# A change to a kernel

A Trainium2 kernel in raw Bass. Each change is traced through the code before it is run; then its result is given, and at the end why.

## The inputs

From the reference program:

~~~python
kernel_name = 'mk_dlrm_tower_d1_rec_r8_a82cc0'
~~~

The reference program's inputs, by name, type and shape:

~~~text
r_dense_features: float32 [2048, 128]
ids: int32 [2048, 26]
tbl_0: float32 [1000, 128]
tbl_1: float32 [1000, 128]
tbl_2: float32 [12500, 128]
tbl_3: float32 [1250, 128]
tbl_4: float32 [125000, 128]
tbl_5: float32 [1250, 128]
tbl_6: float32 [1250, 128]
tbl_7: float32 [1000, 128]
tbl_8: float32 [12500, 128]
tbl_9: float32 [1000, 128]
tbl_10: float32 [12500, 128]
tbl_11: float32 [1000, 128]
tbl_12: float32 [12500, 128]
tbl_13: float32 [1000, 128]
tbl_14: float32 [1000, 128]
tbl_15: float32 [12500, 128]
tbl_16: float32 [1000, 128]
tbl_17: float32 [12500, 128]
tbl_18: float32 [1000, 128]
tbl_19: float32 [1000, 128]
tbl_20: float32 [12500, 128]
tbl_21: float32 [1250, 128]
tbl_22: float32 [12500, 128]
tbl_23: float32 [1000, 128]
tbl_24: float32 [1000, 128]
tbl_25: float32 [1000, 128]
W_top1: float32 [607, 512]
b_top1: float32 [512]
W_top2: float32 [512, 256]
b_top2: float32 [256]
W_top3: float32 [256, 1]
~~~

## The kernel

This version passes the check below.

~~~python
from contextlib import ExitStack
import concourse.bass as bass
from concourse import mybir
F32 = mybir.dt.float32
F32R = mybir.dt.float32r
I32 = mybir.dt.int32
U32 = mybir.dt.uint32
ALU = mybir.AluOpType
ACT = mybir.ActivationFunctionType
P = 128
BATCH = 2048
D = 128
NF = 26
GROUP = 256
NGROUP = BATCH // GROUP
TILES = GROUP // P
NJ, NP = 4, 64
NQ = NP // TILES
SLOTS = NF + 1
ROWS = NJ * SLOTS - 1
VOCAB = [1000, 1000, 12500, 1250, 125000, 1250, 1250, 1000, 12500, 1000, 12500, 1000, 12500,
         1000, 1000, 12500, 1000, 12500, 1000, 1000, 12500, 1250, 12500, 1000, 1000, 1000]
NX = 7
SMALL = 1000
VC = 8
VP = SMALL // VC
PICKED = [f for f in range(NF) if VOCAB[f] == SMALL][:NX]
GATHERED = [f for f in range(NF) if f not in PICKED]
NG = len(GATHERED)
ORDER = GATHERED + PICKED
NPAIR = NF * (NF + 1) // 2
PCH = [(c, min(P, NPAIR - c)) for c in range(0, NPAIR, P)]
OFF = [s * NF - s * (s - 1) // 2 for s in range(NF)]
H1, H2 = 512, 256
M1, M2 = H1 // P, H2 // P
RING = 3
STAGE = 3
HALF = (NX + 1) // 2
TRUNS = [(s, min(4, NG + 1 - s)) for s in range(0, NG + 1, 4)]
TUNITS = [(t, s, n) for t in range(TILES) for s, n in TRUNS]
GUNITS = NP // 4
GTUNITS = [list(range(f, min(f + 4, NF))) for f in range(0, NF, 4)]
PICK_UNITS = [list(range(k, min(k + 2, NX))) for k in range(0, NX, 2)]
FILL = {"G": [0], "L1X": [], "GT": [1, 2], "ZT": [3, 4], "L1": [5], "L2": [6]}
NT = len(TRUNS)
T_FILL = {"L1": range(NT // 2), "L2": range(NT // 2, NT)}
PROLOGUE_T = [range(0), range(0), range(0, 2), range(2, 3), range(3, 4), range(4, NT), range(0)]
LATE = 5
MIDDLE = 2
E0, E1, G0, G1, T0, T1, H0, H1B = range(8)
BANK = {("PICK", u): (E0, E1)[u % 2] for u in range(len(PICK_UNITS))}
BANK |= {("T", u): (T0, T1, G0, G1)[u % 4] for u in range(NT)}
BANK |= {("G", u): (T0, T1, G0, G1)[u % 4] for u in range(GUNITS)}
BANK |= {("T", u): (E0, E1, H0, H1B)[(u - NT) % 4] for u in range(NT, 2 * NT)}
BANK |= {("GT", u): (T0, T1, G0, G1)[u % 4] for u in range(len(GTUNITS))}
BANK |= {("ZT", 0): G1, ("ZT", 1): T0, ("L1", 0): H0, ("L1", 1): H1B, ("L2", 0): H0, ("L2", 1): H1B, ("L3", 0): H0}
USES = list(BANK)
AHEAD = (GUNITS // TILES - 2, GUNITS // TILES - 2)
BEFORE = {use: sum(BANK[o] == BANK[use] for o in USES[:n]) for n, use in enumerate(USES)}
PER_GROUP = [sum(BANK[o] == b for o in USES) for b in range(8)]
FULL_BEFORE = {use: sum(BANK[o] == BANK[use] and o[0] != "PICK" for o in USES[:n]) for n, use in enumerate(USES)}
FULL_PER_GROUP = [sum(BANK[o] == b and o[0] != "PICK" for o in USES) for b in range(8)]
def gram_steps(units):
    steps = []
    for u in units:
        steps += [(v, j) for v, j in ((u, 3), (u - 1, 1), (u, 2), (u - 1, 0)) if v in units]
    return steps + [(units[-1], 1), (units[-1], 0)]
GRAM_STEPS = [gram_steps(range(n)) + gram_steps(range(n, GUNITS)) for n in AHEAD]
def build(nc, dense, idx, rows, gathered_tables, picked_tables, w1p, w1a, w1b, b1, w2, b2, w3,
          ident_in, vid_in, y):
    with ExitStack() as ctx:
        def sb(name, shape, dt=F32):
            return ctx.enter_context(nc.sbuf_tensor(name, shape, dt))
        def sem(name):
            return ctx.enter_context(nc.semaphore(name))
        idx_sb = [sb(f"idx{h}", [P, TILES, NG], U32) for h in (0, 1)]
        dense_sb = [sb(f"dense{h}", [P, TILES, D]) for h in (0, 1)]
        rows_sb = [sb(f"rows{q}", [P, HALF, GROUP], I32) for q in (0, 1)]
        E = sb("E", [P, 2 * TILES, NG, D])
        ET = sb("ET", [P, NP, NJ, SLOTS])
        shared = sb("shared", [P, max(STAGE * VC * D, NP * NF + BATCH)])
        raw = shared[:, 0:STAGE * VC * D].rearrange("p (n m) -> p n m", n=STAGE)
        G = shared[0:ROWS, 0:NP * NF].rearrange("q (p f) -> q p f", p=NP)
        Z = shared[0:NP, NP * NF:NP * NF + NJ * NPAIR].rearrange("p (j m) -> p j m", j=NJ)
        y_row = shared[NP:NP + 1, NP * NF:NP * NF + BATCH]
        table_hi = sb("table_hi", [P, NX, VC * D], F32R)
        table_lo = sb("table_lo", [P, NX, VC * D], F32R)
        onehot = sb("onehot", [P, RING, VC, GROUP], F32R)
        zT_hi = sb("zT_hi", [P, len(PCH), GROUP], F32R)
        zT_lo = sb("zT_lo", [P, len(PCH), GROUP], F32R)
        xT_hi = sb("xT_hi", [P, GROUP], F32R)
        xT_lo = sb("xT_lo", [P, GROUP], F32R)
        h1T = sb("h1T", [P, M1, GROUP])
        h2T = sb("h2T", [P, M2, GROUP])
        ident = sb("ident", [P, P])
        vid = sb("vid", [P, VC])
        w1p_hi = sb("w1p_hi", [P, len(PCH), H1], F32R)
        w1p_lo = sb("w1p_lo", [P, len(PCH), H1], F32R)
        w1d_hi = sb("w1d_hi", [P, H1], F32R)
        w1d_lo = sb("w1d_lo", [P, H1], F32R)
        w1_raw = E[:, 2 * TILES - 1, :, :].rearrange("p a b -> p (a b)")
        w1p_raw = w1_raw[:, 0:len(PCH) * H1].rearrange("p (c m) -> p c m", c=len(PCH))
        w1a_raw = w1_raw[:, 3 * H1:4 * H1]
        w1b_raw = h1T[:, 0:2, :].rearrange("p a b -> p (a b)")
        w2_sb = sb("w2_sb", [P, M1, H2])
        w3_sb = sb("w3_sb", [P, M2])
        b1_sb = sb("b1_sb", [P, M1])
        b2_sb = sb("b2_sb", [P, M2])
        bank = [ctx.enter_context(nc.psum_tensor(f"bank_{n}", [P, 512], F32))
                for n in ("E0", "E1", "G0", "G1", "T0", "T1", "H0", "H1")]
        consts_loaded = sem("consts_loaded")
        weights_loaded = sem("weights_loaded")
        w1_loaded = sem("w1_loaded")
        idx_loaded = [sem(f"idx_loaded{h}") for h in (0, 1)]
        dense_loaded = [sem(f"dense_loaded{h}") for h in (0, 1)]
        rows_loaded = [sem(f"rows_loaded{q}") for q in (0, 1)]
        raw_loaded = [sem(f"raw_loaded{n}") for n in range(STAGE)]
        gathered = [[sem(f"gathered{n}_{k}") for k in range(len(TRUNS))] for n in range(2 * TILES)]
        hi_ready = sem("hi_ready")
        lo_ready = sem("lo_ready")
        w1d_sum = sem("w1d_sum")
        w1_hi_ready = sem("w1_hi_ready")
        w1_ready = sem("w1_ready")
        z_hi_ready = sem("z_hi_ready")
        x_lo_ready = sem("x_lo_ready")
        onehot_ready = sem("onehot_ready")
        onehot_used = sem("onehot_used")
        bank_full = [sem(f"bank_full{b}") for b in range(8)]
        bank_empty = [sem(f"bank_empty{b}") for b in range(8)]
        pe_turns = sem("pe_turns")
        pool_turns = sem("pool_turns")
        block_copied = sem("block_copied")
        y_ready = sem("y_ready")
        y_stored = sem("y_stored")
        block = ctx.enter_context(nc.Block())
        def wait_empty(eng, use, i, h):
            b = BANK[use]
            eng.wait_ge(bank_empty[b], i * (2 * PER_GROUP[b]) + (h * PER_GROUP[b] + BEFORE[use] + 1))
        def wait_copied(eng, uses, i, h):
            for use in {BANK[u]: u for u in uses}.values():
                b = BANK[use]
                eng.wait_ge(bank_empty[b], i * (2 * PER_GROUP[b]) + (h * PER_GROUP[b] + BEFORE[use] + 2))
        def wait_full(eng, use, i, h):
            b = BANK[use]
            n = FULL_PER_GROUP[b]
            eng.wait_ge(bank_full[b], i * (2 * n) + (h * n + FULL_BEFORE[use] + 1))
        def picked(i, h, k):
            return i * (2 * NX) + (h * NX + k + 1)
        def blocks_until(h, step):
            return sum(j > 0 for _, j in GRAM_STEPS[h][:GRAM_STEPS[h].index(step) + 1])
        def group_no(i, h):
            return i * 2 + h
        def et_slots(tile, s, n):
            return ET[:, NQ * tile:NQ * (tile + 1), :, s:s + n].rearrange("d q j f -> d f j q")
        @block.sync
        def _(sync):
            def load_gather_inputs(i, h):
                g = group_no(i, h)
                sync.dma_start(idx_sb[h][:, :, :],
                               idx[bass.ds(g * TILES, TILES), :, :].rearrange("t p f -> p t f")
                               ).then_inc(idx_loaded[h], 16)
                sync.dma_start(dense_sb[h][:, :, :],
                               dense[bass.ds(g * TILES, TILES), :, :].rearrange("t p d -> p t d")
                               ).then_inc(dense_loaded[h], 16)
            def load_rows(i, h, first=False):
                for q in (0, 1):
                    tables = range(q * HALF, min((q + 1) * HALF, NX))
                    if not first:
                        sync.wait_ge(onehot_ready, picked(i, h - 1, tables[-1]))
                    src = rows[:, tables[0]:tables[-1] + 1, bass.ds(group_no(i, h) * GROUP, GROUP)]
                    sync.dma_start(rows_sb[q][:, 0:len(tables), :], src.to_broadcast([P, len(tables), GROUP])
                                   ).then_inc(rows_loaded[q], 16)
            def load_raw(n):
                if n >= STAGE:
                    sync.wait_ge(lo_ready, n - STAGE + 1)
                src = picked_tables[n].rearrange("(p c) d -> p (c d)", c=VC)
                for a, b in ((0, 112), (112, VP)):
                    sync.dma_start(raw[a:b, n % STAGE, :], src[a:b, :]).then_inc(raw_loaded[n % STAGE], 16)
            load_gather_inputs(0, 0)
            load_raw(0)
            load_rows(0, 0, first=True)
            load_raw(1)
            load_raw(2)
            load_gather_inputs(0, 1)
            for n in range(3, NX):
                load_raw(n)
            load_rows(0, 1)
            with sync.Fori(1, NGROUP // 2) as i:
                for h in (0, 1):
                    wait_full(sync, ("T", len(TUNITS) - 1), i - 1, h)
                    load_gather_inputs(i, h)
                    load_rows(i, h)
            sync.wait_ge(y_ready, 1)
            sync.dma_start(y.rearrange("(a s) -> a s", a=1), y_row).then_inc(y_stored, 16)
            sync.wait_ge(y_stored, 16)
        @block.gpsimd
        def _(pool):
            with pool.Fori(0, NGROUP // 2) as i:
                for h in (0, 1):
                    pool.wait_ge(idx_loaded[h], i * 16 + 16)
                    pool.sem_inc(pool_turns, 1)
                    for t in range(TILES):
                        if (h, t) == (1, TILES - 1):
                            pool.wait_ge(w1_ready, 1)
                        for run, (s, n) in enumerate(TRUNS):
                            for table in range(max(s, 1) - 1, s + n - 1):
                                pool.indirect_dma_start(
                                    out=E[:, h * TILES + t, table, :], out_offset=None,
                                    in_=gathered_tables[table],
                                    in_offset=bass.IndirectOffsetOnAxis(ap=idx_sb[h][:, t, table:table + 1], axis=0),
                                ).then_inc(gathered[h * TILES + t][run], 16)
        @block.tensor
        def _(pe):
            def pick(k, i, h, first=False):
                use = ("PICK", k // 2)
                pe.wait_ge(onehot_ready, picked(i, h, k))
                if k % 2 == 0 and not first:
                    wait_empty(pe, use, i, h)
                for c in range(VC):
                    for part in (table_hi, table_lo):
                        last = nc.tensor.matmul(
                            bank[BANK[use]][:, (k % 2) * GROUP:(k % 2 + 1) * GROUP],
                            part[0:VP, k, c * D:(c + 1) * D], onehot[0:VP, k % RING, c, :],
                            start=(c == 0 and part is table_hi), stop=(c == VC - 1 and part is table_lo))
                last.then_inc(onehot_used, 1)
            def fill(stage, i, h, more):
                if more:
                    for k in FILL[stage]:
                        pick(k, i, h + 1)
                    transpose_rows(T_FILL.get(stage, ()), i, h + 1)
            def transpose_rows(units, i, h):
                i, h = (i + 1, 0) if h == 2 else (i, h)
                for u in units:
                    t, s, n = TUNITS[u]
                    if s == 0:
                        pe.wait_ge(dense_loaded[h], i * 16 + 16)
                    tables = n - (s == 0)
                    pe.wait_ge(gathered[h * TILES + t][s // 4], i * (16 * tables) + 16 * tables)
                    wait_empty(pe, ("T", u), i, h)
                    b = BANK["T", u]
                    for k in range(n):
                        src = dense_sb[h][:, t, :] if s + k == 0 else E[:, h * TILES + t, s + k - 1, :]
                        last = nc.tensor.transpose(bank[b][:, k * P:(k + 1) * P], src, ident[:, :])
                    last.then_inc(bank_full[b], 1)
            def gram(units, i, h):
                for u in units:
                    t, first = divmod(u, GUNITS // TILES)
                    if u == 0:
                        wait_copied(pe, [("PICK", n) for n in range(len(PICK_UNITS))], i, h)
                    if first == 0:
                        wait_copied(pe, [("T", n) for n, unit in enumerate(TUNITS) if unit[0] == t], i, h)
                    b = BANK["G", u]
                    wait_empty(pe, ("G", u), i, h)
                    for k in range(4):
                        p = 4 * u + k
                        last = nc.tensor.matmul(
                            bank[b][0:ROWS, k * NJ * NF:(k + 1) * NJ * NF].rearrange("m (j f) -> m j f", j=NJ),
                            ET[:, p, :, :].rearrange("d j s -> d (j s)")[:, 1:], ET[:, p, :, 0:NF],
                            start=True, stop=True)
                    last.then_inc(bank_full[b], 1)
            def l1_out(m):
                return bank[BANK["L1", m // 2]][:, (m % 2) * GROUP:(m % 2 + 1) * GROUP]
            def group(i, h, more=True):
                gram(range(AHEAD[h]), i, h)
                transpose_rows(range(NT, 2 * NT), i, h)
                gram(range(AHEAD[h], GUNITS), i, h)
                fill("G", i, h, more)
                pe.wait_ge(weights_loaded, 16 * 4)
                pe.wait_ge(w1_ready, 1)
                pe.wait_ge(x_lo_ready, i * 2 + (h + 1))
                for u in (0, 1):
                    wait_empty(pe, ("L1", u), i, h)
                    for m in (2 * u, 2 * u + 1):
                        for n, (w, x) in enumerate(((w1d_hi, xT_hi), (w1d_hi, xT_lo), (w1d_lo, xT_hi))):
                            nc.tensor.matmul(l1_out(m), w[:, m * P:(m + 1) * P], x[:, :],
                                             start=(m % 2 == 0 and n == 0), stop=False)
                fill("L1X", i, h, more)
                wait_copied(pe, [("G", u) for u in range(GUNITS)], i, h)
                for u, slots in enumerate(GTUNITS):
                    b = BANK["GT", u]
                    wait_empty(pe, ("GT", u), i, h)
                    pe.sem_inc(pe_turns, 1)
                    for k, s in enumerate(slots):
                        last = nc.tensor.transpose(bank[b][0:NP, k * NJ * SLOTS:k * NJ * SLOTS + ROWS],
                                                   G[:, :, s], ident[0:ROWS, 0:ROWS])
                    last.then_inc(bank_full[b], 1)
                fill("GT", i, h, more)
                wait_copied(pe, [("GT", u) for u in range(len(GTUNITS))], i, h)
                pe.sem_inc(pe_turns, 1)
                for u, chunks in ((0, (0, 1)), (1, (2,))):
                    b = BANK["ZT", u]
                    for c in chunks:
                        c0, n = PCH[c]
                        for j in range(NJ):
                            col = (c - chunks[0]) * GROUP + j * NP
                            last = nc.tensor.transpose(bank[b][0:n, col:col + NP],
                                                       Z[:, j, c0:c0 + n], ident[0:NP, 0:NP])
                    last.then_inc(bank_full[b], 1)
                fill("ZT", i, h, more)
                pe.wait_ge(z_hi_ready, i * 4 + (2 * h + 1))
                for m in range(M1):
                    cols = slice(m * P, (m + 1) * P)
                    for c, (c0, n) in enumerate(PCH):
                        if (m, c) == (0, 2):
                            pe.wait_ge(z_hi_ready, i * 4 + (2 * h + 2))
                        for w in (w1p_hi, w1p_lo):
                            nc.tensor.matmul(l1_out(m), w[0:n, c, cols], zT_hi[0:n, c, :], start=False, stop=False)
                    if m == 0:
                        wait_copied(pe, [("ZT", 0), ("ZT", 1)], i, h)
                    for c, (c0, n) in enumerate(PCH):
                        last = nc.tensor.matmul(l1_out(m), w1p_hi[0:n, c, cols], zT_lo[0:n, c, :], start=False,
                                                stop=(m % 2 == 1 and c == len(PCH) - 1))
                    if m % 2:
                        last.then_inc(bank_full[BANK["L1", m // 2]], 1)
                fill("L1", i, h, more)
                for u in range(M2):
                    b = BANK["L2", u]
                    for c in range(M1):
                        if u == 0 and c % 2 == 0:
                            wait_copied(pe, [("L1", c // 2)], i, h)
                        last = nc.tensor.matmul(bank[b][:, 0:GROUP], w2_sb[:, c, u * P:(u + 1) * P], h1T[:, c, :],
                                                start=(c == 0), stop=(c == M1 - 1))
                    last.then_inc(bank_full[b], 1)
                fill("L2", i, h, more)
                b = BANK["L3", 0]
                for c in range(M2):
                    wait_copied(pe, [("L2", c)], i, h)
                    last = nc.tensor.matmul(bank[b][0:1, 0:GROUP], w3_sb[:, c:c + 1], h2T[:, c, :],
                                            start=(c == 0), stop=(c == M2 - 1))
                last.then_inc(bank_full[b], 1)
            for k in range(NX):
                pe.wait_ge(lo_ready, k + 1)
                pick(k, 0, 0, first=(k // 2 < 2))
                if k == 0:
                    pe.wait_ge(consts_loaded, 16 * 2)
                transpose_rows(PROLOGUE_T[k], 0, 0)
            with pe.Fori(0, NGROUP // 2 - 1) as i:
                group(i, 0)
                group(i, 1)
            group(NGROUP // 2 - 1, 0)
            group(NGROUP // 2 - 1, 1, more=False)
        @block.scalar
        def _(act):
            def copy_rows(units, i, h):
                i, h = (i + 1, 0) if h == 2 else (i, h)
                for u in units:
                    if TUNITS[u][1] // 4 % 2:
                        continue
                    t, s, n = TUNITS[u]
                    b = BANK["T", u]
                    wait_full(act, ("T", u), i, h)
                    if s == 0:
                        nc.scalar.activation(xT_hi[:, :].rearrange("d (j t q) -> d j t q", j=NJ, t=TILES)[:, :, t, :],
                                             bank[b][:, 0:P].rearrange("d (j q) -> d j q", j=NJ), ACT.Copy)
                    nc.scalar.activation(et_slots(t, s, n),
                                         bank[b][:, 0:n * P].rearrange("d (f j q) -> d f j q", f=n, j=NJ),
                                         ACT.Copy).then_inc(bank_empty[b], 1)
            def copy_picked(unit, i, h):
                ks = PICK_UNITS[unit]
                b = BANK["PICK", unit]
                act.wait_ge(onehot_used, picked(i, h, ks[-1]))
                s, n = NG + 1 + ks[0], len(ks)
                nc.scalar.activation(ET[:, :, :, s:s + n].rearrange("d p j f -> d f j p"),
                                     bank[b][:, 0:n * GROUP].rearrange("d (f j p) -> d f j p", f=n, j=NJ),
                                     ACT.Copy).then_inc(bank_empty[b], 1)
            def fill(stage, i, h, more):
                if more:
                    for unit, ks in enumerate(PICK_UNITS):
                        if ks[-1] in FILL[stage]:
                            copy_picked(unit, i, h + 1)
                    copy_rows(T_FILL.get(stage, ()), i, h + 1)
            def copy_gram(units, i, h):
                for u, j in gram_steps(units):
                    b = BANK["G", u]
                    rows = SLOTS * j + NF
                    src = bank[b][0:rows, 0:4 * NJ * NF].rearrange("m (k j f) -> m k j f", k=4, j=NJ)
                    if j == NJ - 1:
                        wait_full(act, ("G", u), i, h)
                    else:
                        act.wait_ge(block_copied, i * (2 * (NJ - 1) * GUNITS)
                                    + (h * (NJ - 1) * GUNITS + blocks_until(h, (u, j + 1))))
                    nc.scalar.activation(G[0:rows, 4 * u:4 * u + 4, :], src[:, :, j, :],
                                         ACT.Copy).then_inc(block_copied if j else bank_empty[b], 1)
            def group(i, h, more=True):
                copy_gram(range(AHEAD[h]), i, h)
                copy_rows(range(NT, 2 * NT), i, h)
                copy_gram(range(AHEAD[h], GUNITS), i, h)
                fill("G", i, h, more)
                fill("L1X", i, h, more)
                for u, slots in enumerate(GTUNITS):
                    b = BANK["GT", u]
                    wait_full(act, ("GT", u), i, h)
                    for k, s in enumerate(slots):
                        src = bank[b][0:NP, k * NJ * SLOTS:(k + 1) * NJ * SLOTS].rearrange("p (j f) -> p j f", j=NJ)
                        last = nc.scalar.activation(Z[:, :, OFF[s]:OFF[s] + NF - s], src[:, :, s:NF], ACT.Copy)
                    last.then_inc(bank_empty[b], 1)
                fill("GT", i, h, more)
                wait_full(act, ("ZT", 0), i, h)
                nc.scalar.activation(zT_hi[:, 0:2, :], bank[BANK["ZT", 0]][:, :].rearrange("m (c s) -> m c s", c=2),
                                     ACT.Copy).then_inc(z_hi_ready, 1)
                wait_full(act, ("ZT", 1), i, h)
                n = PCH[2][1]
                nc.scalar.activation(zT_hi[0:n, 2, :], bank[BANK["ZT", 1]][0:n, 0:GROUP], ACT.Copy
                                     ).then_inc(z_hi_ready, 1)
                fill("ZT", i, h, more)
                b = BANK["L1", 0]
                wait_full(act, ("L1", 0), i, h)
                for m in (0, 1):
                    last = nc.scalar.activation(h1T[:, m, :], bank[b][:, m * GROUP:(m + 1) * GROUP], ACT.Relu,
                                                bias=b1_sb[:, m:m + 1])
                last.then_inc(bank_empty[b], 1)
                fill("L1", i, h, more)
                b = BANK["L2", 0]
                wait_full(act, ("L2", 0), i, h)
                nc.scalar.activation(h2T[:, 0, :], bank[b][:, 0:GROUP], ACT.Relu,
                                     bias=b2_sb[:, 0:1]).then_inc(bank_empty[b], 1)
                fill("L2", i, h, more)
                b = BANK["L3", 0]
                wait_full(act, ("L3", 0), i, h)
                out = y_row[:, bass.ds(group_no(i, h) * GROUP, GROUP)]
                nc.scalar.activation(out.rearrange("a (t j q) -> a j t q", t=TILES, j=NJ),
                                     bank[b][0:1, 0:GROUP].rearrange("a (j t q) -> a j t q", j=NJ, t=TILES),
                                     ACT.Copy).then_inc(bank_empty[b], 1)
            act.dma_start(vid[:, :], vid_in).then_inc(consts_loaded, 16)
            act.dma_start(ident[:, :], ident_in).then_inc(consts_loaded, 16)
            for b in range(8):
                act.sem_inc(bank_empty[b], 1)
            act.dma_start(b1_sb[:, :], b1).then_inc(weights_loaded, 16)
            act.dma_start(b2_sb[:, :], b2).then_inc(weights_loaded, 16)
            act.dma_start(w3_sb[:, :], w3).then_inc(weights_loaded, 16)
            for n in range(NX):
                act.wait_ge(raw_loaded[n % STAGE], 32 * (n // STAGE + 1))
                nc.scalar.activation(table_hi[0:VP, n, :], raw[0:VP, n % STAGE, :], ACT.Copy).then_inc(hi_ready, 1)
                if n == 1:
                    act.dma_start(w1p_raw[:, 0:2, :], w1p[0:2 * P, :].rearrange("(c p) m -> p c m", p=P)
                                  ).then_inc(w1_loaded, 16)
                    act.dma_start(w1p_raw[0:PCH[2][1], 2, :], w1p[2 * P:NPAIR, :]).then_inc(w1_loaded, 16)
                    act.dma_start(w1a_raw, w1a).then_inc(w1_loaded, 16)
                    act.dma_start(w1b_raw, w1b).then_inc(w1_loaded, 16)
                    act.dma_start(w2_sb[:, :, :], w2.rearrange("(c p) m -> p c m", p=P)).then_inc(weights_loaded, 16)
                if n == NX - 2:
                    act.wait_ge(w1_loaded, 16 * 4)
                    nc.scalar.activation(w1p_hi[:, 0:2, :], w1p_raw[:, 0:2, :], ACT.Copy).then_inc(w1_hi_ready, 1)
                    nc.scalar.activation(w1p_hi[0:PCH[2][1], 2, :], w1p_raw[0:PCH[2][1], 2, :], ACT.Copy
                                         ).then_inc(w1_hi_ready, 1)
                for unit, ks in enumerate(PICK_UNITS):
                    if ks[-1] == n - 1:
                        copy_picked(unit, 0, 0)
                if n > 0:
                    copy_rows(PROLOGUE_T[n - 1], 0, 0)
            copy_picked(len(PICK_UNITS) - 1, 0, 0)
            copy_rows(PROLOGUE_T[NX - 1], 0, 0)
            act.wait_ge(w1d_sum, 1)
            nc.scalar.activation(w1d_hi[:, :], w1a_raw, ACT.Copy).then_inc(w1_hi_ready, 1)
            with act.Fori(0, NGROUP // 2 - 1) as i:
                group(i, 0)
                group(i, 1)
            group(NGROUP // 2 - 1, 0)
            group(NGROUP // 2 - 1, 1, more=False)
            wait_copied(act, [("L3", 0)], NGROUP // 2 - 1, 1)
            act.sem_inc(y_ready, 1)
        @block.vector
        def _(dve):
            def make_onehot(k, i, h, first=False):
                q = k // HALF
                if k % HALF == 0:
                    dve.wait_ge(rows_loaded[q], i * 32 + 16 * (h + 1))
                if k >= RING:
                    dve.wait_ge(onehot_used, picked(i, h, k - RING))
                elif not first:
                    dve.wait_ge(onehot_used, picked(i, h - 1, k + RING if k + RING < NX else k))
                for c in range(VC):
                    last = nc.vector.tensor_scalar(onehot[0:VP, k % RING, c, :], rows_sb[q][0:VP, k % HALF, :],
                                                   vid[0:VP, c:c + 1], None, op0=ALU.is_equal)
                last.then_inc(onehot_ready, 1)
            def copy_rows(units, i, h):
                i, h = (i + 1, 0) if h == 2 else (i, h)
                for u in units:
                    if TUNITS[u][1] // 4 % 2 == 0:
                        continue
                    t, s, n = TUNITS[u]
                    b = BANK["T", u]
                    wait_full(dve, ("T", u), i, h)
                    nc.vector.tensor_copy(et_slots(t, s, n),
                                          bank[b][:, 0:n * P].rearrange("d (f j q) -> d f j q", f=n, j=NJ)
                                          ).then_inc(bank_empty[b], 1)
            def group(i, h, more=True):
                if more:
                    for k in range(MIDDLE):
                        make_onehot(k, i, h + 1)
                copy_rows(range(NT, 2 * NT), i, h)
                wait_copied(dve, [("T", u) for u, (_, s, _) in enumerate(TUNITS) if s == 0], i, h)
                nc.vector.tensor_tensor(xT_lo[:, :].rearrange("d (j p) -> d j p", j=NJ),
                                        ET[:, :, :, 0].rearrange("d p j -> d j p"),
                                        xT_hi[:, :].bitcast(F32).rearrange("d (j p) -> d j p", j=NJ),
                                        op=ALU.subtract).then_inc(x_lo_ready, 1)
                if more:
                    for k in range(MIDDLE, LATE):
                        make_onehot(k, i, h + 1)
                for u, (c0, c1, n) in enumerate(((0, 2, P), (2, 3, PCH[2][1]))):
                    b = BANK["ZT", u]
                    dve.wait_ge(z_hi_ready, i * 4 + (2 * h + u + 1))
                    nc.vector.tensor_tensor(zT_lo[0:n, c0:c1, :],
                                            bank[b][0:n, 0:(c1 - c0) * GROUP].rearrange("m (c s) -> m c s", c=c1 - c0),
                                            zT_hi[0:n, c0:c1, :].bitcast(F32),
                                            op=ALU.subtract).then_inc(bank_empty[b], 1)
                if more:
                    for k in range(LATE, NX):
                        make_onehot(k, i, h + 1)
                b = BANK["L1", 1]
                wait_full(dve, ("L1", 1), i, h)
                for m in (2, 3):
                    last = nc.vector.tensor_scalar(h1T[:, m, :], bank[b][:, (m - 2) * GROUP:(m - 1) * GROUP],
                                                   b1_sb[:, m:m + 1], 0.0, op0=ALU.add, op1=ALU.max)
                last.then_inc(bank_empty[b], 1)
                if more:
                    copy_rows(T_FILL["L1"], i, h + 1)
                b = BANK["L2", 1]
                wait_full(dve, ("L2", 1), i, h)
                nc.vector.tensor_scalar(h2T[:, 1, :], bank[b][:, 0:GROUP], b2_sb[:, 1:2], 0.0,
                                        op0=ALU.add, op1=ALU.max).then_inc(bank_empty[b], 1)
                if more:
                    copy_rows(T_FILL["L2"], i, h + 1)
            dve.wait_ge(consts_loaded, 32)
            for n in range(NX):
                make_onehot(n, 0, 0, first=True)
                dve.wait_ge(hi_ready, n + 1)
                nc.vector.tensor_tensor(table_lo[0:VP, n, :], raw[0:VP, n % STAGE, :],
                                        table_hi[0:VP, n, :].bitcast(F32), op=ALU.subtract).then_inc(lo_ready, 1)
                if n > 0:
                    copy_rows(PROLOGUE_T[n - 1], 0, 0)
            copy_rows(PROLOGUE_T[NX - 1], 0, 0)
            dve.wait_ge(w1_loaded, 16 * 4)
            nc.vector.tensor_tensor(w1a_raw, w1a_raw, w1b_raw, op=ALU.add).then_inc(w1d_sum, 1)
            dve.wait_ge(w1_hi_ready, 2)
            nc.vector.tensor_tensor(w1p_lo[:, 0:2, :], w1p_raw[:, 0:2, :], w1p_hi[:, 0:2, :].bitcast(F32),
                                    op=ALU.subtract)
            m = PCH[2][1]
            nc.vector.tensor_tensor(w1p_lo[0:m, 2, :], w1p_raw[0:m, 2, :], w1p_hi[0:m, 2, :].bitcast(F32),
                                    op=ALU.subtract)
            dve.wait_ge(w1_hi_ready, 3)
            nc.vector.tensor_tensor(w1d_lo[:, :], w1a_raw, w1d_hi[:, :].bitcast(F32),
                                    op=ALU.subtract).then_inc(w1_ready, 1)
            with dve.Fori(0, NGROUP // 2 - 1) as i:
                group(i, 0)
                group(i, 1)
            group(NGROUP // 2 - 1, 0)
            group(NGROUP // 2 - 1, 1, more=False)
def _pair_row(a, b):
    f, g = min(a, b), max(a, b)
    return D + NF + f * (2 * NF - f - 1) // 2 + g - f - 1
def kernel(**inputs):
    import numpy as np
    import concourse.bacc as bacc
    from concourse.bass_utils import run_bass_kernel_spmd
    ids = np.ascontiguousarray(inputs["ids"])
    w1 = np.ascontiguousarray(inputs["W_top1"])
    order = [D + f for f in ORDER]
    for a in range(NF):
        order += [_pair_row(ORDER[a], ORDER[b]) for b in range(a + 1, NF)]
    vid = (VC * np.arange(P)[:, None] + np.arange(VC)[None, :]).astype(np.float32)
    host = {
        "dense": np.ascontiguousarray(inputs["r_dense_features"]).reshape(BATCH // P, P, D),
        "idx": np.ascontiguousarray(ids[:, GATHERED]).reshape(BATCH // P, P, NG),
        "rows": np.ascontiguousarray(ids[:, PICKED].T.reshape(NX, NGROUP, TILES, NJ, NQ).transpose(0, 1, 3, 2, 4)
                                     ).reshape(1, NX, BATCH),
        "w1p": np.ascontiguousarray(w1[order]),
        "w1a": np.ascontiguousarray(w1[:D]),
        "w1b": np.ascontiguousarray(w1[-D:]),
        "b1": np.ascontiguousarray(np.asarray(inputs["b_top1"]).reshape(M1, P).T),
        "w2": np.ascontiguousarray(inputs["W_top2"]),
        "b2": np.ascontiguousarray(np.asarray(inputs["b_top2"]).reshape(M2, P).T),
        "w3": np.ascontiguousarray(np.asarray(inputs["W_top3"]).reshape(M2, P).T),
        "ident": np.eye(P, dtype=np.float32),
        "vid": vid,
    }
    for f in range(NF):
        host[f"tbl_{f}"] = np.ascontiguousarray(inputs[f"tbl_{f}"])
    nc = bacc.Bacc("TRN2", target_bir_lowering=False, num_devices=1)
    ap = {k: nc.dram_tensor(f"in_{k}", a.shape, mybir.dt.from_np(a.dtype), kind="ExternalInput").ap()
          for k, a in host.items()}
    y = nc.dram_tensor("y", (BATCH,), F32, kind="ExternalOutput").ap()
    build(nc, ap["dense"], ap["idx"].bitcast(U32), ap["rows"],
          [ap[f"tbl_{f}"] for f in GATHERED], [ap[f"tbl_{f}"] for f in PICKED],
          ap["w1p"], ap["w1a"], ap["w1b"], ap["b1"], ap["w2"], ap["b2"], ap["w3"], ap["ident"], ap["vid"], y)
    r = run_bass_kernel_spmd(nc, [{f"in_{k}": a for k, a in host.items()}], core_ids=[0])
    return r.results[0]["y"].reshape(BATCH, 1)
~~~

## The check

Each version is built for the chip and then run in the instruction-level simulator with its race detector on. The run must end, and the outputs must be finite and agree with the reference within bounds. A version can fail by a data race, a semaphore race, a deadlock, NaN or inf, wrong values, a read of memory that it has not written, or a refusal by the build. The simulator fills memory that was never written with NaN and refuses most reads of bytes that still belong to an earlier tile.

## Change 1, to the kernel above

~~~diff
--- before.py
+++ after.py
@@ -28,9 +28,16 @@
 GATHERED = [f for f in range(NF) if f not in PICKED]
 NG = len(GATHERED)
 ORDER = GATHERED + PICKED
-NPAIR = NF * (NF + 1) // 2
-PCH = [(c, min(P, NPAIR - c)) for c in range(0, NPAIR, P)]
-OFF = [s * NF - s * (s - 1) // 2 for s in range(NF)]
+MAIN = [range(0, 12, 2), range(1, 12, 2)]
+REST = [range(12, NF, 2), range(13, NF, 2)]
+def runs(slots):
+    return sum(NF - s for s in slots)
+NMAIN, NREST = [runs(m) for m in MAIN], [runs(r) for r in REST]
+CHUNK = [NMAIN[0], NMAIN[1], NP + NREST[1]]
+ZCOLS = NMAIN[0] + CHUNK[2]
+REST_ROWS = [(0, NP), (NP, CHUNK[2])]
+OFF = [runs(MAIN[s % 2][:s // 2]) if s in MAIN[s % 2] else
+       NMAIN[0] + NP * (s % 2) + runs(range(REST[s % 2][0], s, 2)) for s in range(NF)]
 H1, H2 = 512, 256
 M1, M2 = H1 // P, H2 // P
 RING = 3
@@ -39,7 +46,7 @@
 TRUNS = [(s, min(4, NG + 1 - s)) for s in range(0, NG + 1, 4)]
 TUNITS = [(t, s, n) for t in range(TILES) for s, n in TRUNS]
 GUNITS = NP // 4
-GTUNITS = [list(range(f, min(f + 4, NF))) for f in range(0, NF, 4)]
+GTUNITS = [list(range(s, min(s + 8, NF), 2)) for s in range(0, NF, 8)]
 PICK_UNITS = [list(range(k, min(k + 2, NX))) for k in range(0, NX, 2)]
 FILL = {"G": [0], "L1X": [], "GT": [1, 2], "ZT": [3, 4], "L1": [5], "L2": [6]}
 NT = len(TRUNS)
@@ -53,7 +60,7 @@
 BANK |= {("G", u): (T0, T1, G0, G1)[u % 4] for u in range(GUNITS)}
 BANK |= {("T", u): (E0, E1, H0, H1B)[(u - NT) % 4] for u in range(NT, 2 * NT)}
 BANK |= {("GT", u): (T0, T1, G0, G1)[u % 4] for u in range(len(GTUNITS))}
-BANK |= {("ZT", 0): G1, ("ZT", 1): T0, ("L1", 0): H0, ("L1", 1): H1B, ("L2", 0): H0, ("L2", 1): H1B, ("L3", 0): H0}
+BANK |= {("ZT", 0): T0, ("ZT", 1): T1, ("L1", 0): H0, ("L1", 1): H1B, ("L2", 0): H0, ("L2", 1): H1B, ("L3", 0): H0}
 USES = list(BANK)
 AHEAD = (GUNITS // TILES - 2, GUNITS // TILES - 2)
 BEFORE = {use: sum(BANK[o] == BANK[use] for o in USES[:n]) for n, use in enumerate(USES)}
@@ -78,28 +85,28 @@
         rows_sb = [sb(f"rows{q}", [P, HALF, GROUP], I32) for q in (0, 1)]
         E = sb("E", [P, 2 * TILES, NG, D])
         ET = sb("ET", [P, NP, NJ, SLOTS])
-        shared = sb("shared", [P, max(STAGE * VC * D, NP * NF + BATCH)])
+        shared = sb("shared", [P, max(STAGE * VC * D, NF * NP + NJ * ZCOLS)])
         raw = shared[:, 0:STAGE * VC * D].rearrange("p (n m) -> p n m", n=STAGE)
-        G = shared[0:ROWS, 0:NP * NF].rearrange("q (p f) -> q p f", p=NP)
-        Z = shared[0:NP, NP * NF:NP * NF + NJ * NPAIR].rearrange("p (j m) -> p j m", j=NJ)
-        y_row = shared[NP:NP + 1, NP * NF:NP * NF + BATCH]
+        G = shared[0:ROWS, 0:NF * NP].rearrange("q (f p) -> q f p", p=NP)
+        Z = shared[:, NF * NP:NF * NP + NJ * ZCOLS].rearrange("p (j m) -> p j m", j=NJ)
+        y_row = sb("y_row", [1, 2, GROUP])
         table_hi = sb("table_hi", [P, NX, VC * D], F32R)
         table_lo = sb("table_lo", [P, NX, VC * D], F32R)
         onehot = sb("onehot", [P, RING, VC, GROUP], F32R)
-        zT_hi = sb("zT_hi", [P, len(PCH), GROUP], F32R)
-        zT_lo = sb("zT_lo", [P, len(PCH), GROUP], F32R)
+        zT_hi = sb("zT_hi", [P, len(CHUNK), GROUP], F32R)
+        zT_lo = sb("zT_lo", [P, len(CHUNK), GROUP], F32R)
         xT_hi = sb("xT_hi", [P, GROUP], F32R)
         xT_lo = sb("xT_lo", [P, GROUP], F32R)
         h1T = sb("h1T", [P, M1, GROUP])
         h2T = sb("h2T", [P, M2, GROUP])
         ident = sb("ident", [P, P])
         vid = sb("vid", [P, VC])
-        w1p_hi = sb("w1p_hi", [P, len(PCH), H1], F32R)
-        w1p_lo = sb("w1p_lo", [P, len(PCH), H1], F32R)
+        w1p_hi = sb("w1p_hi", [P, len(CHUNK), H1], F32R)
+        w1p_lo = sb("w1p_lo", [P, len(CHUNK), H1], F32R)
         w1d_hi = sb("w1d_hi", [P, H1], F32R)
         w1d_lo = sb("w1d_lo", [P, H1], F32R)
         w1_raw = E[:, 2 * TILES - 1, :, :].rearrange("p a b -> p (a b)")
-        w1p_raw = w1_raw[:, 0:len(PCH) * H1].rearrange("p (c m) -> p c m", c=len(PCH))
+        w1p_raw = w1_raw[:, 0:len(CHUNK) * H1].rearrange("p (c m) -> p c m", c=len(CHUNK))
         w1a_raw = w1_raw[:, 3 * H1:4 * H1]
         w1b_raw = h1T[:, 0:2, :].rearrange("p a b -> p (a b)")
         w2_sb = sb("w2_sb", [P, M1, H2])
@@ -130,8 +137,7 @@
         pe_turns = sem("pe_turns")
         pool_turns = sem("pool_turns")
         block_copied = sem("block_copied")
-        y_ready = sem("y_ready")
-        y_stored = sem("y_stored")
+        y_stored = [sem(f"y_stored{h}") for h in (0, 1)]
         block = ctx.enter_context(nc.Block())
         def wait_empty(eng, use, i, h):
             b = BANK[use]
@@ -148,6 +154,11 @@
             return i * (2 * NX) + (h * NX + k + 1)
         def blocks_until(h, step):
             return sum(j > 0 for _, j in GRAM_STEPS[h][:GRAM_STEPS[h].index(step) + 1])
+        def zt_main():
+            return bank[BANK["ZT", 0]][0:NMAIN[0], :].rearrange("m (j a p) -> m a j p", j=NJ, a=2)
+        def zt_rest(a):
+            r0, r1 = REST_ROWS[a]
+            return bank[BANK["ZT", 1]][r0:r1, :].rearrange("m (j a p) -> m a j p", j=NJ, a=2)[:, a, :, :]
         def group_no(i, h):
             return i * 2 + h
         def et_slots(tile, s, n):
@@ -190,9 +201,8 @@
                     wait_full(sync, ("T", len(TUNITS) - 1), i - 1, h)
                     load_gather_inputs(i, h)
                     load_rows(i, h)
-            sync.wait_ge(y_ready, 1)
-            sync.dma_start(y.rearrange("(a s) -> a s", a=1), y_row).then_inc(y_stored, 16)
-            sync.wait_ge(y_stored, 16)
+            for h in (0, 1):
+                sync.wait_ge(y_stored[h], NGROUP // 2 * 16 + 1)
         @block.gpsimd
         def _(pool):
             with pool.Fori(0, NGROUP // 2) as i:
@@ -281,35 +291,32 @@
                     wait_empty(pe, ("GT", u), i, h)
                     pe.sem_inc(pe_turns, 1)
                     for k, s in enumerate(slots):
-                        last = nc.tensor.transpose(bank[b][0:NP, k * NJ * SLOTS:k * NJ * SLOTS + ROWS],
-                                                   G[:, :, s], ident[0:ROWS, 0:ROWS])
+                        last = nc.tensor.transpose(bank[b][:, k * NJ * SLOTS:k * NJ * SLOTS + ROWS],
+                                                   G[:, s:s + 2, :].rearrange("q f p -> q (f p)"),
+                                                   ident[0:ROWS, 0:ROWS])
                     last.then_inc(bank_full[b], 1)
                 fill("GT", i, h, more)
                 wait_copied(pe, [("GT", u) for u in range(len(GTUNITS))], i, h)
                 pe.sem_inc(pe_turns, 1)
-                for u, chunks in ((0, (0, 1)), (1, (2,))):
+                for u, (c0, n) in enumerate(((0, NMAIN[0]), (NMAIN[0], CHUNK[2]))):
                     b = BANK["ZT", u]
-                    for c in chunks:
-                        c0, n = PCH[c]
-                        for j in range(NJ):
-                            col = (c - chunks[0]) * GROUP + j * NP
-                            last = nc.tensor.transpose(bank[b][0:n, col:col + NP],
-                                                       Z[:, j, c0:c0 + n], ident[0:NP, 0:NP])
+                    for j in range(NJ):
+                        last = nc.tensor.transpose(bank[b][0:n, j * P:(j + 1) * P], Z[:, j, c0:c0 + n], ident[:, :])
                     last.then_inc(bank_full[b], 1)
                 fill("ZT", i, h, more)
                 pe.wait_ge(z_hi_ready, i * 4 + (2 * h + 1))
                 for m in range(M1):
                     cols = slice(m * P, (m + 1) * P)
-                    for c, (c0, n) in enumerate(PCH):
+                    for c, n in enumerate(CHUNK):
                         if (m, c) == (0, 2):
                             pe.wait_ge(z_hi_ready, i * 4 + (2 * h + 2))
                         for w in (w1p_hi, w1p_lo):
                             nc.tensor.matmul(l1_out(m), w[0:n, c, cols], zT_hi[0:n, c, :], start=False, stop=False)
                     if m == 0:
                         wait_copied(pe, [("ZT", 0), ("ZT", 1)], i, h)
-                    for c, (c0, n) in enumerate(PCH):
+                    for c, n in enumerate(CHUNK):
                         last = nc.tensor.matmul(l1_out(m), w1p_hi[0:n, c, cols], zT_lo[0:n, c, :], start=False,
-                                                stop=(m % 2 == 1 and c == len(PCH) - 1))
+                                                stop=(m % 2 == 1 and c == len(CHUNK) - 1))
                     if m % 2:
                         last.then_inc(bank_full[BANK["L1", m // 2]], 1)
                 fill("L1", i, h, more)
@@ -379,7 +386,7 @@
                     else:
                         act.wait_ge(block_copied, i * (2 * (NJ - 1) * GUNITS)
                                     + (h * (NJ - 1) * GUNITS + blocks_until(h, (u, j + 1))))
-                    nc.scalar.activation(G[0:rows, 4 * u:4 * u + 4, :], src[:, :, j, :],
+                    nc.scalar.activation(G[0:rows, :, 4 * u:4 * u + 4].rearrange("m f k -> m k f"), src[:, :, j, :],
                                          ACT.Copy).then_inc(block_copied if j else bank_empty[b], 1)
             def group(i, h, more=True):
                 copy_gram(range(AHEAD[h]), i, h)
@@ -391,17 +398,23 @@
                     b = BANK["GT", u]
                     wait_full(act, ("GT", u), i, h)
                     for k, s in enumerate(slots):
-                        src = bank[b][0:NP, k * NJ * SLOTS:(k + 1) * NJ * SLOTS].rearrange("p (j f) -> p j f", j=NJ)
-                        last = nc.scalar.activation(Z[:, :, OFF[s]:OFF[s] + NF - s], src[:, :, s:NF], ACT.Copy)
+                        for a in (0, 1):
+                            src = bank[b][NP * a:NP * (a + 1), k * NJ * SLOTS:(k + 1) * NJ * SLOTS].rearrange(
+                                "p (j f) -> p j f", j=NJ)
+                            last = nc.scalar.activation(
+                                Z[NP * a:NP * (a + 1), :, OFF[s + a]:OFF[s + a] + NF - s - a],
+                                src[:, :, s + a:NF], ACT.Copy)
                     last.then_inc(bank_empty[b], 1)
                 fill("GT", i, h, more)
                 wait_full(act, ("ZT", 0), i, h)
-                nc.scalar.activation(zT_hi[:, 0:2, :], bank[BANK["ZT", 0]][:, :].rearrange("m (c s) -> m c s", c=2),
-                                     ACT.Copy).then_inc(z_hi_ready, 1)
+                n = NMAIN[0]
+                nc.scalar.activation(zT_hi[0:n, 0:2, :].rearrange("m a (j p) -> m a j p", j=NJ),
+                                     zt_main(), ACT.Copy).then_inc(z_hi_ready, 1)
                 wait_full(act, ("ZT", 1), i, h)
-                n = PCH[2][1]
-                nc.scalar.activation(zT_hi[0:n, 2, :], bank[BANK["ZT", 1]][0:n, 0:GROUP], ACT.Copy
-                                     ).then_inc(z_hi_ready, 1)
+                for a, (r0, r1) in enumerate(REST_ROWS):
+                    last = nc.scalar.activation(zT_hi[r0:r1, 2, :].rearrange("m (j p) -> m j p", j=NJ),
+                                                zt_rest(a), ACT.Copy)
+                last.then_inc(z_hi_ready, 1)
                 fill("ZT", i, h, more)
                 b = BANK["L1", 0]
                 wait_full(act, ("L1", 0), i, h)
@@ -417,14 +430,19 @@
                 fill("L2", i, h, more)
                 b = BANK["L3", 0]
                 wait_full(act, ("L3", 0), i, h)
-                out = y_row[:, bass.ds(group_no(i, h) * GROUP, GROUP)]
-                nc.scalar.activation(out.rearrange("a (t j q) -> a j t q", t=TILES, j=NJ),
+                act.wait_ge(y_stored[h], i * 16 + 1)
+                nc.scalar.activation(y_row[:, h, :].rearrange("a (t j q) -> a j t q", t=TILES, j=NJ),
                                      bank[b][0:1, 0:GROUP].rearrange("a (j t q) -> a j t q", j=NJ, t=TILES),
                                      ACT.Copy).then_inc(bank_empty[b], 1)
+                wait_copied(act, [("L3", 0)], i, h)
+                act.dma_start(y[bass.ds(group_no(i, h) * GROUP, GROUP)].rearrange("(a s) -> a s", a=1),
+                              y_row[:, h, :]).then_inc(y_stored[h], 16)
             act.dma_start(vid[:, :], vid_in).then_inc(consts_loaded, 16)
             act.dma_start(ident[:, :], ident_in).then_inc(consts_loaded, 16)
             for b in range(8):
                 act.sem_inc(bank_empty[b], 1)
+            for h in (0, 1):
+                act.sem_inc(y_stored[h], 1)
             act.dma_start(b1_sb[:, :], b1).then_inc(weights_loaded, 16)
             act.dma_start(b2_sb[:, :], b2).then_inc(weights_loaded, 16)
             act.dma_start(w3_sb[:, :], w3).then_inc(weights_loaded, 16)
@@ -432,17 +450,13 @@
                 act.wait_ge(raw_loaded[n % STAGE], 32 * (n // STAGE + 1))
                 nc.scalar.activation(table_hi[0:VP, n, :], raw[0:VP, n % STAGE, :], ACT.Copy).then_inc(hi_ready, 1)
                 if n == 1:
-                    act.dma_start(w1p_raw[:, 0:2, :], w1p[0:2 * P, :].rearrange("(c p) m -> p c m", p=P)
-                                  ).then_inc(w1_loaded, 16)
-                    act.dma_start(w1p_raw[0:PCH[2][1], 2, :], w1p[2 * P:NPAIR, :]).then_inc(w1_loaded, 16)
+                    act.dma_start(w1p_raw[:, :, :], w1p.rearrange("(c p) m -> p c m", p=P)).then_inc(w1_loaded, 16)
                     act.dma_start(w1a_raw, w1a).then_inc(w1_loaded, 16)
                     act.dma_start(w1b_raw, w1b).then_inc(w1_loaded, 16)
                     act.dma_start(w2_sb[:, :, :], w2.rearrange("(c p) m -> p c m", p=P)).then_inc(weights_loaded, 16)
                 if n == NX - 2:
-                    act.wait_ge(w1_loaded, 16 * 4)
-                    nc.scalar.activation(w1p_hi[:, 0:2, :], w1p_raw[:, 0:2, :], ACT.Copy).then_inc(w1_hi_ready, 1)
-                    nc.scalar.activation(w1p_hi[0:PCH[2][1], 2, :], w1p_raw[0:PCH[2][1], 2, :], ACT.Copy
-                                         ).then_inc(w1_hi_ready, 1)
+                    act.wait_ge(w1_loaded, 16 * 3)
+                    nc.scalar.activation(w1p_hi[:, :, :], w1p_raw[:, :, :], ACT.Copy).then_inc(w1_hi_ready, 1)
                 for unit, ks in enumerate(PICK_UNITS):
                     if ks[-1] == n - 1:
                         copy_picked(unit, 0, 0)
@@ -457,8 +471,6 @@
                 group(i, 1)
             group(NGROUP // 2 - 1, 0)
             group(NGROUP // 2 - 1, 1, more=False)
-            wait_copied(act, [("L3", 0)], NGROUP // 2 - 1, 1)
-            act.sem_inc(y_ready, 1)
         @block.vector
         def _(dve):
             def make_onehot(k, i, h, first=False):
@@ -497,13 +509,17 @@
                 if more:
                     for k in range(MIDDLE, LATE):
                         make_onehot(k, i, h + 1)
-                for u, (c0, c1, n) in enumerate(((0, 2, P), (2, 3, PCH[2][1]))):
-                    b = BANK["ZT", u]
-                    dve.wait_ge(z_hi_ready, i * 4 + (2 * h + u + 1))
-                    nc.vector.tensor_tensor(zT_lo[0:n, c0:c1, :],
-                                            bank[b][0:n, 0:(c1 - c0) * GROUP].rearrange("m (c s) -> m c s", c=c1 - c0),
-                                            zT_hi[0:n, c0:c1, :].bitcast(F32),
-                                            op=ALU.subtract).then_inc(bank_empty[b], 1)
+                dve.wait_ge(z_hi_ready, i * 4 + (2 * h + 1))
+                n = NMAIN[0]
+                nc.vector.tensor_tensor(zT_lo[0:n, 0:2, :].rearrange("m a (j p) -> m a j p", j=NJ), zt_main(),
+                                        zT_hi[0:n, 0:2, :].bitcast(F32).rearrange("m a (j p) -> m a j p", j=NJ),
+                                        op=ALU.subtract).then_inc(bank_empty[BANK["ZT", 0]], 1)
+                dve.wait_ge(z_hi_ready, i * 4 + (2 * h + 2))
+                for a, (r0, r1) in enumerate(REST_ROWS):
+                    last = nc.vector.tensor_tensor(zT_lo[r0:r1, 2, :].rearrange("m (j p) -> m j p", j=NJ), zt_rest(a),
+                                                   zT_hi[r0:r1, 2, :].bitcast(F32).rearrange("m (j p) -> m j p", j=NJ),
+                                                   op=ALU.subtract)
+                last.then_inc(bank_empty[BANK["ZT", 1]], 1)
                 if more:
                     for k in range(LATE, NX):
                         make_onehot(k, i, h + 1)
@@ -530,15 +546,13 @@
                 if n > 0:
                     copy_rows(PROLOGUE_T[n - 1], 0, 0)
             copy_rows(PROLOGUE_T[NX - 1], 0, 0)
-            dve.wait_ge(w1_loaded, 16 * 4)
+            dve.wait_ge(w1_loaded, 16 * 3)
             nc.vector.tensor_tensor(w1a_raw, w1a_raw, w1b_raw, op=ALU.add).then_inc(w1d_sum, 1)
+            dve.wait_ge(lo_ready, NX)
+            nc.vector.memset(Z[:, :, :], 0.0)
+            dve.wait_ge(w1_hi_ready, 1)
+            nc.vector.tensor_tensor(w1p_lo[:, :, :], w1p_raw[:, :, :], w1p_hi[:, :, :].bitcast(F32), op=ALU.subtract)
             dve.wait_ge(w1_hi_ready, 2)
-            nc.vector.tensor_tensor(w1p_lo[:, 0:2, :], w1p_raw[:, 0:2, :], w1p_hi[:, 0:2, :].bitcast(F32),
-                                    op=ALU.subtract)
-            m = PCH[2][1]
-            nc.vector.tensor_tensor(w1p_lo[0:m, 2, :], w1p_raw[0:m, 2, :], w1p_hi[0:m, 2, :].bitcast(F32),
-                                    op=ALU.subtract)
-            dve.wait_ge(w1_hi_ready, 3)
             nc.vector.tensor_tensor(w1d_lo[:, :], w1a_raw, w1d_hi[:, :].bitcast(F32),
                                     op=ALU.subtract).then_inc(w1_ready, 1)
             with dve.Fori(0, NGROUP // 2 - 1) as i:
@@ -555,16 +569,21 @@
     from concourse.bass_utils import run_bass_kernel_spmd
     ids = np.ascontiguousarray(inputs["ids"])
     w1 = np.ascontiguousarray(inputs["W_top1"])
-    order = [D + f for f in ORDER]
+    w1p = np.zeros((len(CHUNK) * P, H1), w1.dtype)
     for a in range(NF):
-        order += [_pair_row(ORDER[a], ORDER[b]) for b in range(a + 1, NF)]
+        pairs = [D + ORDER[b] if a == 0 else _pair_row(ORDER[a - 1], ORDER[b]) for b in range(a, NF)]
+        if a in MAIN[a % 2]:
+            first = P * (a % 2) + OFF[a]
+        else:
+            first = 2 * P + OFF[a] - NMAIN[0]
+        w1p[first:first + len(pairs)] = w1[pairs]
     vid = (VC * np.arange(P)[:, None] + np.arange(VC)[None, :]).astype(np.float32)
     host = {
         "dense": np.ascontiguousarray(inputs["r_dense_features"]).reshape(BATCH // P, P, D),
         "idx": np.ascontiguousarray(ids[:, GATHERED]).reshape(BATCH // P, P, NG),
         "rows": np.ascontiguousarray(ids[:, PICKED].T.reshape(NX, NGROUP, TILES, NJ, NQ).transpose(0, 1, 3, 2, 4)
                                      ).reshape(1, NX, BATCH),
-        "w1p": np.ascontiguousarray(w1[order]),
+        "w1p": w1p,
         "w1a": np.ascontiguousarray(w1[:D]),
         "w1b": np.ascontiguousarray(w1[-D:]),
         "b1": np.ascontiguousarray(np.asarray(inputs["b_top1"]).reshape(M1, P).T),
~~~

### Trace

1. The diff, hunk by hunk.
- Constants: `PCH` and the old `OFF` go; `MAIN`, `REST`, `NMAIN`, `CHUNK`, `ZCOLS`, `REST_ROWS` and a new `OFF` come.
- `GTUNITS` holds slot pairs. `ZT` banks move from G1, T0 to T0, T1.
- `shared` is resized, `G` becomes (f p), `Z` spans 128 partitions, `y_row` is a separate tensor, and the weight and zT tiles take `len(CHUNK)`.
- `y_ready` is dropped and `y_stored` becomes two semaphores; sync waits on both. `zt_main` and `zt_rest` are new.
- PE: GT transposes write 128 rows, four transposes fill each ZT bank, and L1 runs over `CHUNK`.
- ACT: G copy permuted, Z copies split by half, zT_hi copies, y DMA per group, y semaphores pre-incremented, w1p loaded and rounded whole.
- DVE: zT_lo subtractions, memset of Z, whole w1p_lo, new counts on `w1_loaded` and `w1_hi_ready`.
- Host: zero-padded `w1p`.

2. Constants. MAIN[0] = 0,2,..,10 gives 156-30 = 126, MAIN[1] gives 120, REST[0] = 12..24 gives 56, REST[1] gives 49; the sum is 351. `CHUNK` = [126,120,113] and `ZCOLS` = 239. OFF[10] = 110, length 16, ends at 126. OFF[11] = 105, length 15, ends at 120. OFF[12] = 126 and OFF[24] = 180, length 2, ends at 182. OFF[13] = 190 and OFF[25] = 238, length 1, ends at 239. Within one half nothing overlaps.

3. Space. `shared` was 3712 columns and is now max(3072, 1664+956) = 3072, so 2560 bytes go; `y_row` adds 2048. The total shrinks.

4. Is the G layout consistent? ACT writes `G[0:rows, :, 4 * u:4 * u + 4]` as (k, f) from a source (k, f). Blocks j = 3,2,1,0 overwrite shrinking row ranges, those of j = 2,1,0 each after its `block_copied` wait. Units touch disjoint elements at stride 64. PE takes `G[:, s:s + 2, :]`, a contiguous [107,128], and writes [128,107] at k*108; the last ends at 3*108+107 = 431, inside 512. For s = 24 the slice is 24:26, in range. ACT reads f in s+a..25, and for j = 3 the highest column is 81+25 = 106, which was written. Column 107 is never read.

5. Do Z and the weights agree? Column 27j+m holds slot m+1 against slot s+a, so Z entries for slot f run over m = f..25. The host takes b = a..25 with `_pair_row(ORDER[a - 1], ORDER[b])`, and `D + ORDER[b]` for slot 0: the same pairs. Rows: even main 0+OFF, odd main 128+OFF, rest 256+OFF-126, so slot 12 sits at 256 and slot 13 at 320. ZT 0 gives rows 0:126 and columns (j a p), and `zt_main` sends a to the chunk. ZT 1 row 64 is Z column 190, which is slot 13, and `zt_rest(1)` takes rows 64:113 with a = 1. These match.

6. Are all Z bytes written before PE reads 128 partitions? The gaps are the odd half at columns 120:126 and 126:190, and the even half at 182:239. `nc.vector.memset(Z[:, :, :], 0.0)` covers them. It overlaps raw slots 1 and 2. `dve.wait_ge(lo_ready, NX)` puts all seven DVE reads first; each of those waited for `hi_ready`, hence for ACT's reads and the raw DMAs. No raw load remains after n = 6.

7. Is the memset ordered before ACT writes Z? It carries no increment. `w1_ready` sits on the later `w1d_lo` subtraction. The Trainium skill's VectorE page says the next op does not start until the pipe empties, and calls the queue strict FIFO; two waits also stand between. PE waits `w1_ready` before L1, then transposes GT, and ACT waits that `bank_full` before touching Z. The chain holds. G is at columns 0:1664, disjoint from Z.

8. Counts for the weights. `w1_loaded` gets w1p, w1a and w1b = 48, and both waits are 16*3. `w1_hi_ready`: one for w1p_hi, one for w1d_hi; DVE waits 1, then 2. The second needs `w1d_sum`, which DVE raised earlier, so no cycle forms. The pool's gather into E slot 3 still waits `w1_ready`, which follows both w1p reads.

9. Banks per group. T0: T0, T4, four G, GT0, ZT0 = 8. T1: T1, four G, GT1, ZT1 = 7. G0 and G1: one T, four G, one GT = 6 each. ZT has no `wait_empty`, but `wait_copied` over all GT covers T0 and T1. Next group's T unit 0 waits 8 uses on T0, ZT 0 included; T unit 1 waits for ZT 1. DVE increments for ZT follow `z_hi_ready`, which follows ACT's GT increments, so the increments are in one order.

10. Bank collisions. ACT reads T0, increments, then reads T1 twice and increments; DVE reads T0 after the first and T1 after the second. PE is on the E and H banks by then, and its next writes to T0 and T1 wait for DVE. While PE fills T1 with ZT 1, ACT reads T0. No overlap on one bank.

11. Operand legality. `zT_lo[64:113]`, the PSUM rows and `zT_hi[64:113]` all start at partition 64, so the quadrants match, and only one input is PSUM. The main subtraction has three free dims (a, j, p), which fits the 3-D tensor_tensor layout. L1 reads zT rows 126, 120 and 113, all written; rows 56:64 of the last chunk are zeros against zero weights.

12. The y path. L3 on H0 has BEFORE 3 and PER_GROUP 4, so `wait_copied` waits i*8+4h+5: 5 for group 0, exactly the L3 copy's count, since the next H0 use belongs to the next group. ACT then issues the DMA. `y_stored[h]` starts at 1: the waits are 1 at i = 0, 17 at i = 1, 49 at i = 3, and sync needs 4*16+1 = 65. Each wait requires every earlier DMA on that semaphore, and only one is in flight per h.

13. Is the pre-increment itself allowed? The Trainium skill's DMA page says a DMA semaphore should be dedicated and be 0 at first DMA use; here ACT adds 1 first. The +1 is issued by ACT before its own DMAs, so the order is fixed and no partial count reaches a threshold. Whether a builder check objects cannot be read from these lines; it remains a modest risk.

14. Reuse across groups. Z is rewritten only after ACT waited ZT's `bank_full`; G after GT's; zT_hi after the L1 and L2 fulls; `y_row[h]` after `y_stored[h]`.

15. Weighing: no certain fault appears. The riskiest new access is PE's read of all 128 Z partitions, closed by the memset together with the `w1_ready` wait. What is left is the mixed use of `y_stored`. The forecast is a pass.

Verdict before the run: it passes the check (chance of passing: 85 in 100).

### Result

The version passed the check.

## Why change 1 passed

A near version failed with a data race:

~~~text
RaceCondition: Single-core race (core 0)
WRITE(shared) without proper synchronization with prior op READ(shared) which is DVE instruction #55, but this WRITE is only synchronized with DVE instructions through #46.
Prior Instruction I-3379 : DVE TensorTensor wait:S[hi_ready]>=6 out=[dt.float32r@table_lo_set+5120:[[7168, 125], [1, 1024]]] in=[dt.float32@shared_set+2048:[[3072, 125], [1, 1024]], dt.float32@table_hi_set+5120:[[7168, 125], [1, 1024]]] op=AluOpType.subtract  update:S[lo_ready]++1
Current Instruction I-3395 : DVE Memset out=[dt.float32@shared_set+1664:[[3072, 128], [1, 956]]] mode=Const constant=0 
~~~

From that version to this one:

~~~diff
--- before.py
+++ after.py
@@ -549,4 +549,5 @@
             dve.wait_ge(w1_loaded, 16 * 3)
             nc.vector.tensor_tensor(w1a_raw, w1a_raw, w1b_raw, op=ALU.add).then_inc(w1d_sum, 1)
+            dve.wait_ge(lo_ready, NX)
             nc.vector.memset(Z[:, :, :], 0.0)
             dve.wait_ge(w1_hi_ready, 1)
~~~

The riskiest place is the added `nc.vector.memset(Z[:, :, :], 0.0)`. Z covers columns 1664 to 2619 of `shared`, so it overlaps raw slot 1 (1024 to 2047) and slot 2 (2048 to 3071). `dve.wait_ge(lo_ready, NX)` makes all seven `table_lo` subtractions complete before the memset.

The near version differs only by that wait. Its message names the pair: the memset at `shared_set+1664`, and the subtraction waiting for `hi_ready` 6, which is n = 5 reading `shared_set+2048`. DVE was synchronized only through #46, while the read was #55. By the message, program order on one DVE queue does not order this write after that read; a semaphore wait or an explicit drain must. The skill pages measure a same-engine read after write as unsafe. The harm of this write after read on a chip is not run.

In the kernel before the change no memset existed. ACT was the first writer of Z, through waits on PE's `bank_full`.

The memset is also needed: PE now transposes `Z[:, j, c0:c0 + n]` over 128 partitions, and ACT leaves the odd half unwritten at 120:126 and 126:190 and the even half at 182:239. `w1_ready`, raised by a later DVE instruction, precedes that read.

The trace in hindsight. The forecast was right. Step 6 decided it: it ties `lo_ready` to the overlap with raw slots 1 and 2, the hazard the near version shows. Recounted, the gaps, the chunk sizes 126, 120 and 113, and the `y_stored` thresholds 1, 17, 49 and 65 hold.

Step 7 rests on "the Trainium skill's VectorE page says ... calls the queue strict FIFO"; the TensorE and PSUM pages say that the queue is strict FIFO. Its other support, the pipe emptying, is on the VectorE page, which adds that the DRAIN is not a data-visibility fence. The pass shows that the checker accepts the chain through `w1_ready`.

The result settles step 13's doubt for the build and simulator: the pre-increment of `y_stored` is accepted. It settles nothing about the chip.

To carry over. When a change adds a write over a buffer that aliases a staging area, list the same engine's earlier reads of those columns and find the wait or explicit drain that covers the last of them, since this checker did not take DVE queue order as enough.
